# A change to a kernel

A Trainium2 kernel in raw Bass. Each change is traced through the code before it is run; then its result is given, and at the end why.

## The inputs

From the reference program:

~~~python
kernel_name = 'mk_decoder_preln_d1_seqx_r4_d9ed11'
~~~

The reference program's inputs, by name, type and shape:

~~~text
x: float32 [64, 128, 256]
ctx_1024: float32 [64, 128, 256]
L0_attn_qkv_w: float32 [256, 768]
L0_attn_qkv_b: float32 [768]
L0_attn_rq_w: float32 [256, 64]
L0_attn_rq_b: float32 [64]
L0_attn_rkv_w: float32 [256, 128]
L0_attn_rkv_b: float32 [128]
L0_attn_rout_w: float32 [64, 256]
L0_attn_rout_b: float32 [256]
L0_attn_out_w: float32 [256, 256]
L0_attn_out_b: float32 [256]
L0_attn_gl_w: float32 [16, 1]
L0_attn_gr_w: float32 [16, 1]
L0_xattn_Wq: float32 [256, 256]
L0_xattn_bq: float32 [256]
L0_xattn_Wk: float32 [256, 256]
L0_xattn_bk: float32 [256]
L0_xattn_Wv: float32 [256, 256]
L0_xattn_bv: float32 [256]
L0_xattn_gamma: float32 [256]
L0_xattn_beta: float32 [256]
L0_ffn_slot_init: float32 [64, 256]
L0_ffn_slot_scale: float32 [64, 1]
L0_ffn_w1: float32 [128, 512]
L0_ffn_b1: float32 [128]
L0_ffn_w2: float32 [64, 128]
L0_ffn_b2: float32 [64]
L0_ffn_gru_wih: float32 [768, 256]
L0_ffn_gru_whh: float32 [768, 256]
L0_ffn_gru_bih: float32 [768]
L0_ffn_gru_bhh: float32 [768]
L0_ffn_wv: float32 [256, 256]
L0_ffn_bv: float32 [256]
L0_ffn_wo: float32 [256, 256]
L0_ffn_bo: float32 [256]
L0_ffn_tau: float32 [1]
~~~

## The kernel

This version passes the check below. Parts that the changes do not touch are left out, as marked.

~~~python
from contextlib import ExitStack
import concourse.bass as bass
from concourse import mybir
F32 = mybir.dt.float32
BF16 = mybir.dt.bfloat16
ALU = mybir.AluOpType
ACT = mybir.ActivationFunctionType
AX = mybir.AxisListType
B, S, D = 64, 128, 256
C = D // 128
H, HD = 16, 16
LH, LAT = 4, S // 2
HW = 32
ONE = HD + 1
VW = H * (HD + 1)
NPAIR = B // 2
PT = 2 * S
GROUPS = 8
NPROD = 6
SPLIT = NPROD * HD
STACK = SPLIT + 2
# ... lines 22 to 28 stand in the diff
class At:
    def __init__(self, i, off, by=2):
        self.i, self.off, self.by = i, off, by
    @property
    def row(self):
        return self.i * (2 * self.by) + 2 * self.off
    @property
    def par(self):
        return self.off % 2
    def back(self, k=1):
        return At(self.i, self.off - k, self.by)
    @property
    def real(self):
        return not isinstance(self.i, int) or 0 <= self.off < NPAIR
    @property
    def last(self):
        return isinstance(self.i, int) and self.off == NPAIR - 1
    def count(self, per, k):
        return self.i * (self.by * per) + (self.off * per + k)
    def turn(self, per, k):
        return self.i * (self.by // 2 * per) + (self.off // 2 * per + k)
def wait(eng, sem, value):
    if isinstance(value, int) and value <= 0:
        return
    eng.wait_ge(sem, value)
def pairs(eng, step, last, ahead=0, by=2):
    for k in range(2 * by):
        step(At(0, k))
    with eng.Fori(0, (NPAIR - 2 * by - ahead * by) // by) as i:
        for k in range(by):
            step(At(i, 2 * by + k, by))
    for k in range(NPAIR - ahead * by, NPAIR + last):
        step(At(0, k))
def decoder(nc, a, out):
    with ExitStack() as ctx:
        def sem(name):
            return ctx.enter_context(nc.semaphore(name))
        def sb(name, shape, dt=F32):
            return ctx.enter_context(nc.sbuf_tensor(name, shape, dt))
        score_banks = ctx.enter_context(nc.psum_tensor("score_banks", [128, 4, 512], F32))
        bank = [score_banks[:, b, :] for b in range(4)]
        bank += [ctx.enter_context(nc.psum_tensor(f"bank{b}", [128, 512], F32)) for b in range(4, 8)]
        x_sb = sb("x_sb", [128, B, D])
        ident = sb("ident", [128, 128])
        ident_bf = sb("ident_bf", [128, 128], BF16)
        with ExitStack() as kept:
            cross = CrossWeights(nc, kept)
            with ExitStack() as scope:
                attentions(nc, scope, sem, a, bank, x_sb, ident, ident_bf, cross)
            with ExitStack() as scope:
                cross_attention(nc, scope, sem, a, score_banks, bank, x_sb, ident, ident_bf, cross)
        with ExitStack() as scope:
            slots(nc, scope, sem, a, out, bank, x_sb, ident)
class CrossWeights:
    def __init__(self, nc, scope):
        def sb(name, shape, dt=F32):
            return scope.enter_context(nc.sbuf_tensor(name, shape, dt))
        self.w_qk = sb("w_qk_b", [128, C, 4, 128])
        self.b_qk = sb("b_qk_b", [128, 4])
        self.w_v = sb("w_v_b", [128, C, D])
        self.b_v = sb("b_v_b", [128, D])
        self.gamma = sb("gamma", [128, D])
        self.beta = sb("beta", [128, D])
        self.mask = sb("mask_b", [128, 4, 128], BF16)
        self.row_half = sb("row_half", [128, 2])
        self.b_k = sb("b_k_half", [128, 2, 2])
        self.pick_f = sb("pick_f", [128, 4])
        self.pick = sb("pick", [128, 4, 128], BF16)
        self.minus_half = sb("minus_half", [128, 2])
        self.eps = sb("eps", [128, 2])
def attentions(nc, scope, sem, a, bank, x_sb, ident, ident_bf, cross):
    def sb(name, shape, dt=F32):
        return scope.enter_context(nc.sbuf_tensor(name, shape, dt))
    w_qk = [sb("w_qk_a", [128, C, 4, 128]), cross.w_qk]
    b_qk = [sb("b_qk_a", [128, 4]), cross.b_qk]
    w_v = [sb("w_v_a", [128, C, VW + LH * HD]), cross.w_v]
    b_v = [sb("b_v_a", [128, VW + LH * HD]), cross.b_v]
# ... lines 106 to 112 left out
    gamma, beta = cross.gamma, cross.beta
    ones_sq = sb("ones_sq", [128, 128])
    mask = [sb("mask_a", [128, 4, 128], BF16), cross.mask]
# ... lines 116 to 125 left out
    minus_half, eps = cross.minus_half, cross.eps
# ... lines 127 to 174 left out
    made, made_v = sem("consts_made_pool"), sem("consts_made_dve")
    def by_head(x):
        return x.rearrange("p (h n) -> p h n", n=HD + 1)
    with nc.Block() as block:
# ... lines 179 to 183 left out
        rows = [(b_v[0][:, VW:], a["attn_v_b"][D:]), (b_v[1], a["xattn_v_b"]), (b_out, a["attn_out_b"]),
# ... lines 185 to 187 left out
        gate_loads += [(by_head(b_v[0][:, 0:VW])[:, :, 0:HD],
# ... lines 189 to 191 left out
                       (w_rout[HD:HD + 1, 0:D], a["attn_rout_b"].unsqueeze(0))]
        gate_loads += [(w_rout[HW * h:HW * h + HD, 0:D], a["attn_rout_w"][HD * h:HD * h + HD, :]) for h in range(LH)]
        by_row = a["xattn_qk_b"].rearrange("(d hh) g -> hh d g", hh=H // 2)
        @block.sync
        def _(sp):
            sp.dma_start(x_sb[:, 0:4, :], a["x"].rearrange("s p d -> p s d")[:, 0:4, :]).then_inc(loaded, 16)
            sp.wait_ge(made_v, 1)
            for tile, src in gate_loads:
                sp.dma_start(tile[:], src).then_inc(gate_loaded, 16)
            sp.dma_start(qk_f[:], a["xattn_qk_w"].rearrange("p c g n -> p (c g n)")
                         .rearrange("p (a n) -> p a n", a=4)).then_inc(cross_loaded, 16)
            for hh in range(H // 2):
                sp.dma_start(cross.b_qk[HD * hh:HD * hh + HD, :], by_row[hh]).then_inc(cross_loaded, 16)
            for tile, src in loads:
                sp.dma_start(tile[:], src).then_inc(loaded, 16)
            for tile, src in rows:
                sp.dma_start(tile[:], src.partition_broadcast(128)).then_inc(loaded, 16)
            sp.wait_ge(gate_loaded, 16 * len(gate_loads))
            sp.wait_ge(loaded, 16 * (1 + len(loads) + len(rows)))
        @block.vector
        def _(dve):
            nc.vector.memset(w_rout[:], 0.0).then_inc(made_v, 1)
            for t in range(2):
                nc.vector.memset(v_heads[t][:], 0.0).then_inc(made_v, 1)
                nc.vector.memset(rv_heads[t][:], 0.0).then_inc(made_v, 1)
            nc.vector.memset(lat_rows[:], 0.5).then_inc(made_v, 1)
            nc.vector.memset(lat_f[:], 0.0).then_inc(made_v, 1)
            dve.wait_ge(made_v, 7)
            nc.vector.memset(k_stack[0][SPLIT:STACK, :, :], 1.0).then_inc(made_v, 1)
            for t in range(2):
                nc.vector.memset(v_heads[t][:, :, :, ONE:ONE + 1], 1.0).then_inc(made_v, 1)
            nc.vector.memset(lat_rows[0:2, :], 0.0).then_inc(made_v, 1)
            dve.wait_ge(gate_loaded, 16 * len(gate_loads))
            terms = [(w_v[0][:, :, 0:VW].rearrange("p c (h n) -> p c h n", n=HD + 1), gate_l, tmp[0][:]),
                     (by_head(b_v[0][:, 0:VW]).unsqueeze(1), gate_l, tmp[1][:, 0:1, :])]
            for w, g, products in terms:
                n = w.shape[1]
                nc.vector.tensor_tensor(products.rearrange("p c (h n) -> p c h n", n=HD), w[:, :, :, 0:HD],
                                        g[:].unsqueeze(1).unsqueeze(1).to_broadcast([128, n, H, HD]),
                                        ALU.mult).then_inc(made_v, 1)
            nc.vector.tensor_tensor(tmp[1][:, 1, :].rearrange("p (h n) -> p h n", n=HD),
                                    w_rout[:, 0:D].rearrange("p (h n) -> p h n", n=HD),
                                    gate_r[:].unsqueeze(1).to_broadcast([128, H, HD]), ALU.mult).then_inc(made_v, 1)
            dve.wait_ge(made_v, 14)
            for w, g, products in terms:
                nc.vector.tensor_reduce(w[:, :, :, HD], products.rearrange("p c (h n) -> p c h n", n=HD), AX.X,
                                        ALU.add).then_inc(made_v, 1)
            nc.vector.tensor_reduce(w_rout[:, D:], tmp[1][:, 1, :].rearrange("p (h n) -> p h n", n=HD), AX.X,
                                    ALU.add).then_inc(made_v, 1)
            dve.wait_ge(made_v, 17)
            dve.wait_ge(made, 6)
            nc.vector.tensor_reduce(cross.row_half[:], ident[:].rearrange("p (i s d) -> p s i d", s=2, d=HD), AX.XY,
                                    ALU.add).then_inc(cross_made, 1)
            nc.vector.tensor_reduce(cross.pick_f[:],
                                    ident[:].rearrange("p (i u j) -> p j u i", i=4, j=4)[:, :, 0:2, :], AX.XY,
                                    ALU.add).then_inc(cross_made, 1)
            dve.wait_ge(cross_loaded, 16 * (1 + H // 2))
            nc.vector.tensor_copy(cross.w_qk[:].rearrange("p c g (hh d) -> p (c g) hh d", d=HD),
                                  qk_f[:].rearrange("p a n -> p (a n)")
                                  .rearrange("p (a d hh) -> p a hh d", a=4 * C, hh=H // 2)).then_inc(cross_made, 1)
            dve.wait_ge(cross_made, 3)
            nc.vector.tensor_tensor(cross.b_k[:], cross.b_qk[:, 2:4].unsqueeze(1).to_broadcast([128, 2, 2]),
                                    cross.row_half[:].unsqueeze(2).to_broadcast([128, 2, 2]),
                                    ALU.mult).then_inc(cross_made, 1)
            nc.vector.tensor_copy(cross.pick[:], cross.pick_f[:].unsqueeze(2).to_broadcast([128, 4, 128])
                                  ).then_inc(cross_made, 1)
            dve.wait_ge(cross_made, 5)
        @block.gpsimd
        def _(pool):
            nc.gpsimd.memset(minus_half[:], -0.5)
            nc.gpsimd.memset(ones_sq[:], 1.0).then_inc(made, 1)
            nc.gpsimd.memset(mask[0][:], 0.0).then_inc(made, 1)
            nc.gpsimd.memset(mask[1][:], 0.0).then_inc(made, 1)
            nc.gpsimd.memset(mask_lat[:], 0.0).then_inc(made, 1)
            nc.gpsimd.memset(eps[:], LN_EPS).then_inc(made, 1)
            pool.wait_ge(made, 5)
            nc.gpsimd.affine_select(out=ident[:], in_=ones_sq[:], pattern=[[-1, 128]], compare_op=ALU.is_equal,
# ... lines 269 to 279 stand in the diff
            pool.wait_ge(made, MADE - 1)
            nc.gpsimd.memset(k_stack[1][SPLIT:STACK, :, :], 1.0).then_inc(made, 1)
            pool.wait_ge(made, MADE)
    attn_phase(nc, sem, locals(), local=True)
def attn_phase(nc, sem, t, local):
    ph = 0 if local else 1
    P = "ab"[ph]
    a, bank, x_sb, ident, ident_bf = t["a"], t["bank"], t["x_sb"], t["ident"], t["ident_bf"]
    var_eps, minus_half, eps, pool_turn, sp_turn = (
        t[k] for k in ("var_eps", "minus_half", "eps", "pool_turn", "sp_turn"))
    out_stats, out_moments, out_var_eps, out_rstd = (
        t[k] for k in ("out_stats", "out_moments", "out_var_eps", "out_rstd"))
    (ctx_in, stats, moments, rstd, xn, xn_t, ctx_t, qk_f, qk_rest, qk_part, lat_f, lat_raw, lat_rest, lat_part) = (
        t[k] for k in ("ctx_in", "stats", "moments", "rstd", "xn", "xn_t", "ctx_t", "qk_f", "qk_rest", "qk_part",
                       "lat_f", "lat_raw", "lat_rest", "lat_part"))
    (q_stack, k_stack, rq_stack, rk_stack, v_heads, rv_heads, v_raw, neg_max, max_part, max_t, probs_t, av_t) = (
        t[k] for k in ("q_stack", "k_stack", "rq_stack", "rk_stack", "v_heads", "rv_heads", "v_raw", "neg_max",
                       "max_part", "max_t", "probs_t", "av_t"))
    (sums, inv, attn, lat_max, lat_s, lat_p, lat_sum, lat_inv, lat_w, lat_pd, lat_pt, lat_out, remote, remote_g) = (
        t[k] for k in ("sums", "inv", "attn", "lat_max", "lat_s", "lat_p", "lat_sum", "lat_inv", "lat_w", "lat_pd",
                       "lat_pt", "lat_out", "remote", "remote_g"))
    (tmp, z_local, z_remote, gate_z, gate_t, gate, mix_t, x_bias, q_tok, lat_rows) = (
        t[k] for k in ("tmp", "z_local", "z_remote", "gate_z", "gate_t", "gate", "mix_t", "x_bias", "q_tok", "lat_rows"))
    w_qk, b_qk, w_v, b_v, mask = (t[k][ph] for k in ("w_qk", "b_qk", "w_v", "b_v", "mask"))
    w_lat, b_lat, w_rout, w_out, b_out, gamma, beta, mask_lat = (
        t[k] for k in ("w_lat", "b_lat", "w_rout", "w_out", "b_out", "gamma", "beta", "mask_lat"))
    tr_bank, proj_bank, score_bank, av_bank, back_bank, out_bank = (
        bank[0], bank[1:3], bank[3:5], bank[5], bank[6], bank[7])
    v_bank = (tr_bank, proj_bank[0]) if local else (out_bank, tr_bank)
    only_local = """lat_filled lat_evac lat_ready ls_filled lmax_done lsub_done lexp_done lsum_step lp_ready
        lpT_filled lpT_ready lo_filled lo_ready remote_filled remote_ready z_in z_ready tanh_ready
        gate_ready mixed mixT_filled mixT_ready out_filled xb_ready""".split()
    only_context = "ctxT_filled ctxT_ready v_relu qT_filled qT_ready sum_ready norm_ready norm_step norm_eps norm_scaled".split()
    def s(name):
        return None if name in (only_context if local else only_local) else sem(f"{P}_{name}")
    x_loaded = [s(f"x_loaded{i}") for i in range(2)]
    ln_step, xn_ready = s("ln_step"), s("xn_ready")
    ln_eps, ln_scaled = s("ln_eps"), s("ln_scaled")
    norm_eps, norm_scaled = s("norm_eps"), s("norm_scaled")
    xnT_filled, xnT_ready = s("xnT_filled"), s("xnT_ready")
    ctxT_filled, ctxT_ready = s("ctxT_filled"), s("ctxT_ready")
    q_filled, k_filled, q_ready, k_ready = s("q_filled"), s("k_filled"), s("q_ready"), s("k_ready")
    lat_filled, lat_evac, lat_ready = s("lat_filled"), s("lat_evac"), s("lat_ready")
    v_filled, v_ready, v_relu = s("v_filled"), s("v_ready"), s("v_relu")
    part_step = s("part_step")
    stacked = [s(f"stacked{i}") for i in range(2)]
    lat_stacked = [s(f"lat_stacked{i}") if local else None for i in range(2)]
    max_stacked = [s(f"max_stacked{i}") for i in range(2)]
    sc_filled, max_done = s("sc_filled"), s("max_done")
    max_step = s("max_step")
    maxT_filled, maxT_ready = s("maxT_filled"), s("maxT_ready")
    sct_filled, exp_done, masked = s("sct_filled"), s("exp_done"), s("masked")
    av_filled, av_ready = s("av_filled"), s("av_ready")
    back_filled, sum_step, attn_ready = s("back_filled"), s("sum_step"), s("attn_ready")
    ls_filled, lmax_done, lsub_done, lexp_done = s("ls_filled"), s("lmax_done"), s("lsub_done"), s("lexp_done")
    lsum_step, lp_ready = s("lsum_step"), s("lp_ready")
    lpT_filled, lpT_ready, lo_filled, lo_ready = s("lpT_filled"), s("lpT_ready"), s("lo_filled"), s("lo_ready")
    remote_filled, remote_ready = s("remote_filled"), s("remote_ready")
    mix_step, z_in, z_ready, tanh_ready, gate_ready = (
        s("mix_step"), s("z_in"), s("z_ready"), s("tanh_ready"), s("gate_ready"))
    mixed, mixT_filled, mixT_ready = s("mixed"), s("mixT_filled"), s("mixT_ready")
    out_filled, xb_ready, x_done = s("out_filled"), s("xb_ready"), s("x_done")
    qT_filled, qT_ready = s("qT_filled"), s("qT_ready")
    sum_ready, norm_ready, norm_step = s("sum_ready"), s("norm_ready"), s("norm_step")
    STEPS = 3 * 2 + (4 if local else 0)
    STACKED = 16 * NPROD * 2
    source = (a["x"] if local else a["ctx"]).rearrange("s p d -> p s d")
    CAME = 16 if local else 0
    EARLY = 2
    LAG = 2 if local else 3
    with nc.Block() as block:
        @block.sync
        def _(sp):
            def load(at):
# ... lines 354 to 363 left out
            def step(at):
                p = at.par
                wait(sp, av_filled, at.count(GROUPS, -GROUPS))
                if at.off >= 2:
                    sp.sem_inc(sp_turn, 1)
# ... lines 369 to 372 left out
                for what, part in order:
# ... lines 374 to 378 left out
                    for j in range(NPROD):
                        rows = slice(HD * j, HD * j + HD)
# ... lines 381 to 384 left out
                        if what == "q" and Q_PART[j] == part:
                            sp.dma_start(q_stack[p][rows, :, :], qk_part[part][:, 0:2, :]).then_inc(stacked[p], 16)
                        if what == "k" and K_PART[j] == part:
                            sp.dma_start(k_stack[p][rows, :, :], qk_part[part][:, 2:4, :]).then_inc(stacked[p], 16)
                        if what == "lat" and Q_PART[j] == part:
                            sp.dma_start(rq_stack[p][rows, :, :], lat_part[part][0:64, :]).then_inc(lat_stacked[p], 16)
                        if what == "lat" and K_PART[j] == part:
                            sp.dma_start(rk_stack[p][rows, :, :],
# ... lines 393 to 407 left out
        def _(pe):
# ... lines 409 to 470 left out
            def scores(at, g):
# ... lines 472 to 478 left out
                pe.matmul(dst[:], ident_bf[:], mask[:].rearrange("p j k -> p (j k)"), start=True, stop=False,
                          skip_group_check=True)
                for j in range(4):
                    mm = pe.matmul(dst[:, 128 * j:128 * j + 128], q_stack[at.par][0:SPLIT, h0 + j, S * tt:S * tt + S],
                                   k_stack[at.par][0:SPLIT, h0 + j, S * tt:S * tt + S],
                                   start=False, stop=(j == 3), skip_group_check=True)
                mm.then_inc(sc_filled, 1)
            def max_transpose(at):
# ... lines 487 to 489 left out
                for tt in range(2):
                    mm = pe.transpose(dst[0:2 * H, S * tt:S * tt + S],
                                      max_part[:, tt, :, :].rearrange("p a h -> p (a h)"), ident_bf[:])
                mm.then_inc(maxT_filled, 1)
            def lat_scores(at, tt):
# ... lines 495 to 498 left out
                pe.matmul(dst, ident_bf[:], mask_lat[:].rearrange("p h l -> p (h l)"), start=True, stop=False,
                          skip_group_check=True)
                for h in range(LH):
                    mm = pe.matmul(dst[:, LAT * h:LAT * h + LAT], rq_stack[at.par][0:SPLIT, h, S * tt:S * tt + S],
                                   rk_stack[at.par][0:SPLIT, h, LAT * tt:LAT * tt + LAT],
                                   start=False, stop=(h == LH - 1), skip_group_check=True)
# ... lines 505 to 519 left out
            def lat_values(at):
                pe.wait_ge(lpT_ready, at.count(2, 2))
                pe.wait_ge(v_ready, at.count(2, 2))
                for tt in range(2):
                    for h in range(LH):
                        mm = pe.matmul(tr_bank[HW * h:HW * h + HW, S * tt:S * tt + S],
                                       rv_heads[at.par][:, tt, h, :], lat_pt[tt][:, h, :], start=True, stop=True,
                                       skip_group_check=True)
                mm.then_inc(lo_filled, 1)
            def remote_out(at):
                pe.wait_ge(lo_ready, at.count(1, 1))
                for tt in range(2):
                    pe.matmul(out_bank[:, D * tt:D * tt + D], lat_out[:, S * tt:S * tt + S], w_rout[:, 0:D],
                              start=True, stop=True, skip_group_check=True)
                for tt in range(2):
                    mm = pe.matmul(tr_bank[:, PT + H * tt:PT + H * tt + H], lat_out[:, S * tt:S * tt + S], w_rout[:, D:],
                                   start=True, stop=True, skip_group_check=True)
                mm.then_inc(remote_filled, 1)
            def scores_t(at, g):
# ... lines 539 to 545 left out
                for j in range(4):
                    mm = pe.matmul(dst[:, 128 * j:128 * j + 128], k_stack[at.par][0:STACK, h0 + j, S * tt:S * tt + S],
                                   q_stack[at.par][0:STACK, h0 + j, S * tt:S * tt + S],
                                   start=True, stop=True, skip_group_check=True)
                mm.then_inc(sct_filled, 1)
            def values(at, g):
# ... lines 552 to 557 left out
                for j in range(4):
                    mm = pe.matmul(av_bank[HW * j:HW * j + HW, 128 * (g % 4):128 * (g % 4) + 128],
                                   v_heads[at.par][:, tt, h0 + j, :], probs_t[g % 4][:, j, :],
                                   start=True, stop=True, skip_group_check=True)
# ... lines 562 to 583 left out
            def project_out(at):
                pe.wait_ge(mixT_ready, at.count(1, 1))
                pe.wait_ge(remote_ready, at.count(1, 1))
                for tt in range(2):
                    for c in range(C):
                        mm = pe.matmul(out_bank[:, D * tt:D * tt + D], mix_t[:, tt, c, :], w_out[:, c, :],
                                       start=(c == 0), stop=(c == C - 1), skip_group_check=True)
# ... lines 591 to 783 left out
        def _(dve):
# ... lines 785 to 820 left out
            def normalise(at, tt):
# ... lines 822 to 832 left out
                nc.vector.tensor_tensor(attn[:, tt, :].rearrange("p (h n) -> p h n", n=HD), src[:, :, 0:HD],
                                        inv[:, tt, :].unsqueeze(2).to_broadcast([128, H, HD]),
# ... lines 835 to 883 left out
            def lat_center(at):
# ... lines 885 to 890 left out
                nc.vector.tensor_tensor(lat_s[:].rearrange("p t h l -> p (t h) l"), src,
                                        lat_max[:].rearrange("p t h -> p (t h)").unsqueeze(2)
                                        .to_broadcast([128, 2 * LH, LAT]), ALU.subtract).then_inc(lsub_done, 1)
# ... lines 894 to 970 left out
        def _(pool):
# ... lines 972 to 980 left out
            def mask_weights(at, g):
                pool.wait_ge(exp_done, at.count(GROUPS, g + 1))
                pool.sem_inc(pool_turn, 1)
                pt = probs_t[g % 4]
                nc.gpsimd.affine_select(out=pt[:], in_=pt[:], pattern=[[0, 4], [1, 128]], compare_op=ALU.is_ge,
                                        fill=0.0, base=-1 if local else 0, channel_multiplier=-1).then_inc(masked, 1)
            def heads(x):
                return x[:].rearrange("p t (h n) -> p (t h) n", n=HD)
            def bias_x(at):
                wait(pool, x_done, at.count(1, 0))
                nc.gpsimd.tensor_tensor(x_bias[:], x_pair(at), b_out[:].unsqueeze(1).to_broadcast([128, 2, D]),
# ... lines 992 to 997 left out
            def mix(at):
                pool.wait_ge(mix_step, at.count(2, 1))
                pool.wait_ge(gate_ready, at.count(1, 1))
                nc.gpsimd.tensor_tensor(heads(tmp[0]), heads(tmp[2]),
                                        gate[:].rearrange("p t h -> p (t h)").unsqueeze(2)
                                        .to_broadcast([128, 2 * H, HD]), ALU.mult).then_inc(mix_step, 1)
# ... lines 1004 to 1013 left out
            def scale_normed(at):
                pool.wait_ge(norm_ready, at.count(1, 1))
                nc.gpsimd.tensor_tensor(tmp[2][:], tmp[1][:], gamma[:].unsqueeze(1).to_broadcast([128, 2, D]),
                                        ALU.mult).then_inc(mix_step, 1)
                pool.wait_ge(mix_step, at.count(2, 1))
                nc.gpsimd.tensor_tensor(tmp[3][:], tmp[2][:], beta[:].unsqueeze(1).to_broadcast([128, 2, D]),
# ... lines 1020 to 1022 left out
            def lat_weights(at):
                pool.wait_ge(lsum_step, at.count(3, 3))
                wait(pool, lpT_filled, at.count(2, 0))
                nc.gpsimd.tensor_tensor(
                    lat_pd[:].rearrange("p t h l r -> p (t h) l r"),
                    lat_p[:].rearrange("p t h l -> p (t h) l").unsqueeze(3).to_broadcast([128, 2 * LH, LAT, 2]),
                    lat_w[:].rearrange("p t h -> p (t h)").unsqueeze(2).unsqueeze(3)
                    .to_broadcast([128, 2 * LH, LAT, 2]), ALU.mult).then_inc(lp_ready, 1)
            def step(at):
                prev, old = at.back(), at.back(2)
                between = {}
                second = At(at.i, at.off + 2)
                if local:
                    if old.real:
                        less_remote(old)
                        mix(old)
                        bias_x(old)
                else:
                    if old.real:
                        add_normed(old)
                    if old.real:
                        out_deviation(old)
                if local and prev.real:
                    between[2] = lambda: lat_weights(prev)
                for g in range(GROUPS):
                    if g in between:
                        between[g]()
                    if prev.real:
                        mask_weights(prev, g)
                if not local and old.real:
                    scale_normed(old)
                if at.real and second.real:
                    x_deviation(second)
            x_deviation(At(0, 0))
            x_deviation(At(0, 1))
            pairs(pool, step, 2, ahead=1)
def cross_attention(nc, scope, sem, a, score_banks, bank, x_sb, ident, ident_bf, cross):
    def sb(name, shape, dt=F32):
        return scope.enter_context(nc.sbuf_tensor("c_" + name, shape, dt))
    def s(name):
        return sem("c_" + name)
    ctx_in = [sb(f"ctx_in{i}", [128, 2, D]) for i in range(2)]
    stats = sb("stats", [128, 2, 6])
    moments = sb("moments", [128, 2, 2])
    var_eps = sb("var_eps", [128, 2])
    rstd = sb("rstd", [128, 2])
    out_stats = sb("out_stats", [128, 2, 6])
    out_moments = sb("out_moments", [128, 2, 2])
    out_var_eps = sb("out_var_eps", [128, 2])
    out_rstd = sb("out_rstd", [128, 2])
    xn = sb("xn", [128, 2, D])
    xn_t = sb("xn_t", [128, C, PT])
    ctx_t = sb("ctx_t", [128, C, PT])
    q_f = [sb(f"q_f{i}", [128, 2, PT]) for i in range(2)]
    k_z = [[sb(f"k_z{i}_{half}", [128, 2, PT]) for half in range(2)] for i in range(2)]
    v_raw = sb("v_raw", [128, 2, D])
    v_heads = [sb(f"v_heads{i}", [128, 2, H, HW]) for i in range(2)]
    q_tok = [sb(f"q_tok{i}", [128, 2, D]) for i in range(2)]
    neg_max = sb("neg_max", [128, 2, H])
    max_part = sb("max_part", [128, 2, 128], BF16)
    max_t = sb("max_t", [128, 2, 128], BF16)
    probs_t = [sb(f"probs_t{i}", [128, H, 128]) for i in range(2)]
    av_t = [sb(f"av_t{i}", [128, 4, 128]) for i in range(2)]
    sums = sb("sums", [128, 2, H])
    inv = sb("inv", [128, 2, H])
    attn = sb("attn", [128, 2, D])
    summed = sb("summed", [128, 2, D])
    normed = sb("normed", [128, 2, D])
    scaled = sb("scaled", [128, 2, D])
    shifted = sb("shifted", [128, 2, D])
    k_bank, q_bank, av_bank, back_bank = bank[4:8]
    v_bank, ctxT_bank, xT_bank, maxT_bank, qT_bank = k_bank, k_bank, q_bank, av_bank, back_bank
    all_scores = score_banks[:].rearrange("p b n -> p (b n)").rearrange("p (h k) -> p h k", k=128)
    set_up = s("set_up")
    ctx_loaded = [s(f"ctx_loaded{i}") for i in range(2)]
    ln_step, ln_eps, ln_scaled, xn_ready = s("ln_step"), s("ln_eps"), s("ln_scaled"), s("xn_ready")
    xnT_filled, xnT_ready, ctxT_filled, ctxT_ready = s("xnT_filled"), s("xnT_ready"), s("ctxT_filled"), s("ctxT_ready")
    q_filled, q_ready, k_filled, k_ready = s("q_filled"), s("q_ready"), s("k_filled"), s("k_ready")
    v_filled, v_ready, v_relu = s("v_filled"), s("v_ready"), s("v_relu")
    qT_filled, qT_ready = s("qT_filled"), s("qT_ready")
    sc_filled, max_done, max_step = s("sc_filled"), s("max_done"), s("max_step")
    maxT_filled, maxT_ready = s("maxT_filled"), s("maxT_ready")
    sct_filled, exp_done, masked = s("sct_filled"), s("exp_done"), s("masked")
    av_filled, av_ready, back_filled = s("av_filled"), s("av_ready"), s("back_filled")
# ... lines 1107 to 1112 stand in the diff
        return not isinstance(at.i, int) or at.off + 1 < NPAIR
    with nc.Block() as block:
        @block.sync
        def _(sp):
            def load(at):
                wait(sp, ctxT_filled, at.count(1, -1))
                wait(sp, ctx_loaded[at.par], at.turn(16, 0))
                sp.dma_start(ctx_in[at.par][:], source[:, bass.ds(at.row, 2), :]).then_inc(ctx_loaded[at.par], 16)
            def step(at):
                if at.back(-2).real:
                    load(at.back(-2))
            load(At(0, 0))
            load(At(0, 1))
            pairs(sp, step, TAIL, ahead=1)
        @block.tensor
        def _(pe):
            def transpose_x(at):
                pe.wait_ge(xn_ready, at.count(1, 1))
                wait(pe, q_ready, at.count(1, 0))
                for tt in range(2):
                    for c in range(C):
                        mm = pe.transpose(xT_bank[:, c * PT + tt * S:c * PT + tt * S + S],
                                          xn[:, tt, 128 * c:128 * c + 128], ident[:])
                mm.then_inc(xnT_filled, 1)
            def transpose_ctx(at):
                pe.wait_ge(ctx_loaded[at.par], at.turn(16, 16))
                wait(pe, v_ready, at.count(1, 0))
                for tt in range(2):
                    for c in range(C):
                        mm = pe.transpose(ctxT_bank[:, c * PT + tt * S:c * PT + tt * S + S],
                                          ctx_in[at.par][:, tt, 128 * c:128 * c + 128], ident[:])
                mm.then_inc(ctxT_filled, 1)
            def project(dst, first, src):
                for e in range(2):
                    for c in range(C):
                        mm = pe.matmul(dst[:, e * PT:e * PT + PT], cross.w_qk[:, c, first + e, :], src[:, c, :],
                                       start=(c == 0), stop=(c == C - 1), skip_group_check=True)
                return mm
            def project_k(at):
                pe.wait_ge(ctxT_ready, at.count(1, 1))
                project(k_bank, 2, ctx_t).then_inc(k_filled, 1)
            def project_q(at):
                pe.wait_ge(xnT_ready, at.count(1, 1))
                project(q_bank, 0, xn_t).then_inc(q_filled, 1)
            def project_v(at):
                pe.wait_ge(k_ready, at.count(1, 1))
                for tt in range(2):
                    for c in range(C):
                        mm = pe.matmul(v_bank[:, D * tt:D * tt + D], ctx_t[:, c, S * tt:S * tt + S], cross.w_v[:, c, :],
                                       start=(c == 0), stop=(c == C - 1), skip_group_check=True)
                mm.then_inc(v_filled, 1)
            def transpose_q(at):
                pe.wait_ge(q_ready, at.count(1, 1))
                wait(pe, attn_ready, at.count(2, -2))
                for tt in range(2):
                    for e in range(2):
                        mm = pe.transpose(qT_bank[:, D * tt + 128 * e:D * tt + 128 * e + 128],
                                          q_f[at.par][:, e, S * tt:S * tt + S], ident[:])
                mm.then_inc(qT_filled, 1)
            def group(i):
                return slice(32 * i, 32 * i + 32)
            def slot(i, j):
                return score_banks[:, i, 128 * j:128 * j + 128]
            def scores(at, tt):
                if tt == 0:
                    pe.wait_ge(q_ready, at.count(1, 1))
# ... lines 1179 to 1189 stand in the diff
                        mm = pe.matmul(slot(i, j), q_f[at.par][group(i), j % 2, toks],
                                       k_z[at.par][j // 2][group(i), j % 2, toks],
                                       start=False, stop=(j == 3), skip_group_check=True)
                mm.then_inc(sc_filled, 1)
            def max_transpose(at, tt):
                pe.wait_ge(max_step, at.count(4, 2 * tt + 2))
                if tt == 0:
                    wait(pe, av_ready, at.count(2, 0))
                else:
                    pe.wait_ge(maxT_ready, at.count(2, 1))
                pe.transpose(maxT_bank[:].bitcast(BF16)[:, 0:128], max_part[:, tt, :],
                             ident_bf[:]).then_inc(maxT_filled, 1)
            def scores_t(at, tt):
                if tt == 0:
                    pe.wait_ge(max_done, at.count(2, 2))
                pe.wait_ge(maxT_ready, at.count(2, tt + 1))
                toks = slice(S * tt, S * tt + S)
                for j in range(4):
                    for i in range(4):
                        if tt == 1 and j == 0:
                            pe.wait_ge(exp_done, at.count(8, i + 1))
                        pe.matmul(slot(i, j), k_z[at.par][j // 2][group(i), j % 2, toks],
                                  q_f[at.par][group(i), j % 2, toks], start=True, stop=False, skip_group_check=True)
                    for i in range(4):
                        mm = pe.matmul(slot(i, j), cross.pick[group(i), j, :], max_t[group(i), tt, :],
                                       start=False, stop=True, skip_group_check=True)
                mm.then_inc(sct_filled, 1)
            def values(at, tt):
                if tt == 0:
                    pe.wait_ge(v_relu, at.count(1, 1))
                    pe.wait_ge(maxT_ready, at.count(2, 2))
                else:
                    pe.wait_ge(av_ready, at.count(2, 1))
                for h in range(H):
                    g, j = h // 4, h % 4
                    if j == 0:
                        pe.wait_ge(masked, at.count(8, 4 * tt + g + 1))
                    mm = pe.matmul(av_bank[HW * j:HW * j + HW, 128 * g:128 * g + 128], v_heads[at.par][:, tt, h, :],
                                   probs_t[tt][:, h, :], start=True, stop=True, skip_group_check=True)
                mm.then_inc(av_filled, 1)
            def back(at, tt):
                pe.wait_ge(av_ready, at.count(2, tt + 1))
                if tt == 0:
                    pe.wait_ge(qT_ready, at.count(1, 2 if more(at) else 1))
                else:
                    pe.wait_ge(attn_ready, at.count(2, 1))
                for g in range(4):
                    mm = pe.transpose(back_bank[:, 128 * g:128 * g + 128], av_t[tt][:, g, :], ident[:])
                mm.then_inc(back_filled, 1)
            def step(at):
                prev, old, following = at.back(), at.back(2), at.back(-1)
                if prev.real:
                    scores(prev, 0)
                if old.real:
                    back(old, 0)
                    values(old, 1)
                if at.real:
                    project_k(at)
                if prev.real:
                    scores(prev, 1)
                    max_transpose(prev, 0)
                if old.real:
                    back(old, 1)
                if at.real:
                    project_q(at)
                if prev.real:
                    scores_t(prev, 0)
                if at.real:
                    project_v(at)
                if prev.real:
                    max_transpose(prev, 1)
                if at.real:
                    transpose_q(at)
                if prev.real:
                    scores_t(prev, 1)
# ... lines 1265 to 1274 left out
        def _(act):
# ... lines 1276 to 1285 left out
            def evac_k(at):
                act.wait_ge(k_filled, at.count(1, 1))
                wait(act, sct_filled, at.count(2, -2))
                for half in range(2):
                    for e in range(2):
                        ins = nc.scalar.activation(k_z[at.par][half][:, e, :], k_bank[:, e * PT:e * PT + PT], ACT.Relu,
                                                   bias=cross.b_k[:, half, e:e + 1],
                                                   scale=cross.row_half[:, half:half + 1])
                ins.then_inc(k_ready, 1)
            def evac_q(at):
                act.wait_ge(q_filled, at.count(1, 1))
                wait(act, sct_filled, at.count(2, -2))
                for e in range(2):
                    ins = nc.scalar.activation(q_f[at.par][:, e, :], q_bank[:, e * PT:e * PT + PT], ACT.Relu,
                                               bias=cross.b_qk[:, e:e + 1])
# ... lines 1301 to 1319 left out
            def exp(at, tt):
                act.wait_ge(sct_filled, at.count(2, tt + 1))
                wait(act, av_filled, at.count(2, tt - 1))
                for g in range(4):
                    nc.scalar.activation(probs_t[tt][:, 4 * g:4 * g + 4, :].rearrange("p j q -> p (j q)"),
                                         score_banks[:, g, :], ACT.Exp, scale=SCALE).then_inc(exp_done, 1)
# ... lines 1326 to 1357 left out
        def _(dve):
# ... lines 1359 to 1392 left out
            def bias_v(at):
                dve.wait_ge(v_filled, at.count(1, 1))
                wait(dve, v_relu, at.count(1, 0))
                nc.vector.tensor_tensor(v_raw[:], v_bank[:].rearrange("p (t d) -> p t d", t=2),
                                        cross.b_v[:].unsqueeze(1).to_broadcast([128, 2, D]), ALU.add).then_inc(v_ready, 1)
            def normalise(at, tt):
# ... lines 1399 to 1405 left out
                nc.vector.tensor_tensor(attn[:, tt, :].rearrange("p (h n) -> p h n", n=HD), src[:, :, 0:HD],
                                        inv[:, tt, :].unsqueeze(2).to_broadcast([128, H, HD]),
# ... lines 1408 to 1462 left out
        def _(pool):
            def x_pair(at):
                return x_sb[:, bass.ds(at.row, 2), :]
            def one_over_deviation(at, moments, var_eps, rstd, step, with_eps, done):
                pool.wait_ge(step, at.count(2, 2))
                nc.gpsimd.tensor_tensor(var_eps[:], moments[:, :, 1], cross.eps[:], ALU.add).then_inc(with_eps, 1)
                pool.wait_ge(with_eps, at.count(1, 1))
                nc.gpsimd.tensor_tensor(rstd[:], var_eps[:], cross.minus_half[:], ALU.pow).then_inc(done, 1)
# ... lines 1471 to 1474 left out
            def mask_weights(at, tt):
                for g in range(4):
                    pool.wait_ge(exp_done, at.count(8, 4 * tt + g + 1))
                    pool.sem_inc(pool_turn, 1)
                    heads = probs_t[tt][:, 4 * g:4 * g + 4, :]
                    nc.gpsimd.affine_select(out=heads, in_=heads, pattern=[[0, 4], [1, 128]], compare_op=ALU.is_ge,
                                            fill=0.0, base=0, channel_multiplier=-1).then_inc(masked, 1)
# ... lines 1482 to 1486 left out
            def scale_normed(at):
                pool.wait_ge(norm_ready, at.count(1, 1))
                nc.gpsimd.tensor_tensor(scaled[:], normed[:], cross.gamma[:].unsqueeze(1).to_broadcast([128, 2, D]),
                                        ALU.mult).then_inc(shift_step, 1)
                pool.wait_ge(shift_step, at.count(2, 1))
                nc.gpsimd.tensor_tensor(shifted[:], scaled[:], cross.beta[:].unsqueeze(1).to_broadcast([128, 2, D]),
# ... lines 1493 to 1512 left out
def slots(nc, scope, sem, a, out, bank, x_sb, ident):
    def sb(name, shape, dt=F32):
        return scope.enter_context(nc.sbuf_tensor(name, shape, dt))
# ... lines 1516 to 1588 left out
    with nc.Block() as block:
        loads = [(w1, a["ffn_w1"]), (b1, a["ffn_b1"]), (w2, a["ffn_w2"]), (w_ih, a["ffn_w_ih"]), (w_hh, a["ffn_w_hh"]),
                 (wv, a["ffn_wv"]), (wo, a["ffn_wo"]), (bv, a["ffn_bv"])]
        rows = [(b2, a["ffn_b2"]), (tau, a["ffn_tau"]), (b_ih, a["ffn_b_ih"]), (b_hh, a["ffn_b_hh"]), (b_o, a["ffn_bo"])]
        @block.sync
        def _(sp):
            for tile, src in loads:
                sp.dma_start(tile[:], src).then_inc(loaded, 16)
            for tile, src in rows:
# ... lines 1598 to 1602 left out
            sp.wait_ge(loaded, 16 * (len(loads) + len(rows) + 4))
        @block.vector
        def _(dve):
# ... lines 1606 to 1610 left out
            dve.wait_ge(loaded, 16 * (len(loads) + len(rows) + 4))
            nc.vector.tensor_scalar(slot0[:], slot_init[:], slot_scale[:, 0:1], None, ALU.mult).then_inc(prep_v, 1)
            nc.vector.tensor_copy(bv_cols[:], bv[:].unsqueeze(2).to_broadcast([128, C, 128])).then_inc(prep_v, 1)
# ... lines 1614 to 1639 left out
        def _(pe):
# ... lines 1641 to 1644 left out
            for c in range(C):
                mm = pe.matmul(bank[1][:, c:c + 1], slot0[0:SLOTS, 128 * c:128 * c + 128], mean_w[:],
                               start=True, stop=True, skip_group_check=True)
# ... lines 1648 to 1656 left out
            for d in range(C):
                for c in range(C):
                    pe.matmul(bank[5][:, D * d:D * d + D], wv[:, c, 128 * d:128 * d + 128], wo[:, c, :],
                              start=(c == 0), stop=(c == C - 1), skip_group_check=True)
# ... lines 1661 to 1665 left out
    def s(name):
        return sem(f"f_{name}")
# ... lines 1668 to 1681 left out
    with nc.Block() as block:
# ... lines 1683 to 1693 left out
        def _(pe):
            def slot_inputs(at):
                pe.wait_ge(alpha_ready, at.count(2, 2))
                wait(pe, giT_ready, at.count(1, 0))
                for tt in range(2):
                    half = slice(SLOTS * tt, SLOTS * tt + SLOTS)
                    mm = pe.matmul(in_bank[half, 0:XW], alpha[at.par][:, tt, half], xn[at.off % BY][:, tt, :],
                                   start=True, stop=True, skip_group_check=True)
                mm.then_inc(in_filled, 1)
            def route(at):
                pe.wait_ge(hid_ready, at.count(1, 1))
                wait(pe, logit_ready, at.count(1, 0))
                for tt in range(2):
                    mm = pe.matmul(logit_bank[:, SLOTS * tt:SLOTS * tt + SLOTS], h_t[:, S * tt:S * tt + S], w2[:],
                                   start=True, stop=True, skip_group_check=True)
# ... lines 1709 to 1752 left out
            def give_out(at):
# ... lines 1754 to 1756 left out
                for tt in range(2):
                    mm = pe.matmul(out_bank[:, D * tt:D * tt + D], alpha_t[at.off % BY][:, tt, :], slot_val[:],
                                   start=True, stop=True, skip_group_check=True)
# ... lines 1760 to 1813 left out
        def _(dve):
# ... lines 1815 to 1843 left out
            def route_logits(at):
                dve.wait_ge(logit_filled, at.count(1, 1))
                wait(dve, exp_ready, at.count(1, 0))
                nc.vector.scalar_tensor_tensor(logits[:], logit_bank[:, 0:2 * SLOTS].rearrange("p (t n) -> p t n", t=2),
                                               inv_tau[:, 0:1], b2[:].unsqueeze(1).to_broadcast([128, 2, SLOTS]),
# ... lines 1849 to 1940 left out
        def _(pool):
# ... lines 1942 to 1956 left out
            def bias_x(at):
                wait(pool, y_ready, at.count(1, 0))
                nc.gpsimd.tensor_tensor(x_bias[:], x_sb[:, bass.ds(at.row, 2), :],
                                        b_o[:].unsqueeze(1).to_broadcast([128, 2, D]), ALU.add).then_inc(xb_ready, 1)
# ... lines 1961 to 2027 left out
~~~

## The check

Each version is built for the chip and then run in the instruction-level simulator with its race detector on. The run must end, and the outputs must be finite and agree with the reference within bounds. A version can fail by a data race, a semaphore race, a deadlock, NaN or inf, wrong values, a read of memory that it has not written, or a refusal by the build. The simulator fills memory that was never written with NaN and refuses most reads of bytes that still belong to an earlier tile.

## Change 1, to the kernel above

~~~diff
--- before.py
+++ after.py
@@ -22,7 +22,7 @@
 SLOTS, TOPK = 64, 8
 LN_EPS = 1e-5
 NEG = -1e30
-MADE = 13
+MADE = 16
 SCALE = float(HD) ** -0.5
 Q_PART = (0, 0, 1, 1, 0, 2)
 K_PART = (0, 1, 0, 1, 2, 0)
@@ -269,11 +269,15 @@
                                     fill=0.0, base=0, channel_multiplier=1).then_inc(made, 1)
             nc.gpsimd.affine_select(out=mask[0][:], in_=mask[0][:], pattern=[[0, 4], [-1, 128]], compare_op=ALU.is_ge,
                                     fill=NEG, base=-1, channel_multiplier=1).then_inc(made, 1)
-            nc.gpsimd.affine_select(out=mask[1][:], in_=mask[1][:], pattern=[[0, 4], [-1, 128]], compare_op=ALU.is_ge,
-                                    fill=NEG, base=0, channel_multiplier=1).then_inc(made, 1)
+            for r in range(4):
+                pool.wait_ge(made, 7 + r)
+                rows = mask[1][32 * r:32 * r + 32]
+                nc.gpsimd.affine_select(out=rows, in_=rows, pattern=[[32, 4], [-1, 128]], compare_op=ALU.is_ge,
+                                        fill=NEG, base=0, channel_multiplier=1).then_inc(made, 1)
+            pool.wait_ge(made, 11)
             nc.gpsimd.affine_select(out=mask_lat[:], in_=mask_lat[:], pattern=[[0, LH], [-2, LAT]], compare_op=ALU.is_ge,
                                     fill=NEG, base=-2, channel_multiplier=1).then_inc(made, 1)
-            pool.wait_ge(made, 9)
+            pool.wait_ge(made, 12)
             nc.gpsimd.memset(mask[0][0:1, :, 0:1], 0.0).then_inc(made, 1)
             nc.gpsimd.memset(mask_lat[0:2, :, 0:1], 0.0).then_inc(made, 1)
             nc.gpsimd.tensor_copy(ident_bf[:], ident[:]).then_inc(made, 1)
@@ -1107,6 +1111,7 @@
     sum_step, attn_ready, sum_ready = s("sum_step"), s("attn_ready"), s("sum_ready")
     norm_step, norm_eps, norm_scaled, norm_ready = s("norm_step"), s("norm_eps"), s("norm_scaled"), s("norm_ready")
     shift_step, x_done, pool_turn = s("shift_step"), s("x_done"), s("pool_turn")
+    pe_turn = s("pe_turn")
     source = a["ctx"].rearrange("s p d -> p s d")
     TAIL = 3
     def more(at):
@@ -1179,11 +1184,16 @@
                     pe.wait_ge(k_ready, at.count(1, 1))
                 else:
                     pe.wait_ge(max_done, at.count(2, 1))
+                    pe.sem_inc(pe_turn, 1)
                 for i in range(4):
                     if tt == 0:
                         wait(pe, exp_done, at.count(8, i - 3))
-                    pe.matmul(score_banks[:, i, :], ident_bf[:], cross.mask[:].rearrange("p j k -> p (j k)"),
-                              start=True, stop=False, skip_group_check=True)
+                        pe.sem_inc(pe_turn, 1)
+                    for c in range(4):
+                        rows = group((i + c) % 4)
+                        pe.matmul(score_banks[group(c), i, :].rearrange("p (j k) -> p j k", j=4), ident_bf[rows, rows],
+                                  cross.mask[rows, c, :].unsqueeze(1).to_broadcast([32, 4, 128]),
+                                  start=True, stop=False, skip_group_check=True)
                 toks = slice(S * tt, S * tt + S)
                 for j in range(4):
                     for i in range(4):
~~~

### Trace

1. The hunks in order.
 - `MADE` goes from 13 to 16. It counts the semaphore `made`.
 - The Pool set-up builds `mask[1]` (`cross.mask`, [128, 4, 128] bf16) by four selects on 32-partition slices with waits 7+r. The later waits become 11 and 12.
 - A semaphore `pe_turn` is added in `cross_attention`.
 - `scores` adds `pe.sem_inc(pe_turn, 1)` after its waits. It replaces one 128-row mask matmul per score bank by four 32x32-tile matmuls, with rows `group((i + c) % 4)` and output partitions `group(c)`.

2. Counting `made`. Five incrementing memsets give 5, `ident` gives 6 and `mask[0]` gives 7.
 - The loop waits 7, 8, 9, 10 and leaves 8, 9, 10, 11. `wait_ge(made, 11)` follows, and `mask_lat` gives 12.
 - `wait_ge(made, 12)` then stands before two memsets and a copy, which give 13, 14, 15. `MADE - 1` = 15 is met.
 - The `k_stack[1]` memset gives 16, and the last wait is 16.
 - Every new wait equals the total issued so far, so no subset of increments can meet it early. The DVE's `dve.wait_ge(made, 6)` sits below all of the changed part.

3. Are the Pool slices legal, and do they read written bytes? `memset(mask[1][:], 0.0)` is among the five covered by `pool.wait_ge(made, 5)`. Each slice starts at 0, 32, 64 or 96 and is selected in place, so each Q7 core touches only its own partitions. Inside the function `rows` is a local name, so the outer list `rows` read by the sync function is untouched. Closed.

4. What does the mask hold now? The pattern `[[32, 4], [-1, 128]]` with base 0 and multiplier 1 keeps 0 where p + 32c - k >= 0 and fills NEG elsewhere.
 - With p counted from the slice start, `mask[32r+p, c, k]` is the causal row of query 32c+p, the same for every r.
 - If p were the absolute partition, slices r = 1..3 would be wrong. The Trainium skill does not say which. The remaining risk is that counting, since `base=0` for all r relies on the slice start.

5. The algebra of one tile, i=1, c=3: rows = group(0). `ident_bf[0:32, 0:32]` is the 32x32 identity, and the moving operand is `mask[0:32, 3, :]` repeated four times. The output partition 96+m gets mask[m, 3, k], the causal row of query 96+m.
 - For i=0, c=0 the rows are 0..31, and the output is queries 0..31.
 - For i=3, c=1 the rows are group(0), and the output partitions are 32..63 with plane 1.
 - A diagonal block of `ident_bf` is an identity for any r, so all sixteen agree with the old mask. NEG in bf16 is multiplied by 1 or 0 as before.

6. Shapes. The output `score_banks[group(c), i, :]` is [32, 512] viewed as [32, 4, 128]: one bank, 512 fp32. The moving AP is 32 partitions by 4 by 128 with a zero step in a free dimension. Partitions come from dim 0 only, as required. The stationary and moving operands share the partitions `rows`, and tile (32r, 32c) matches the operand starts. Closed as legal.

7. `start=True` flags. Does one tile's clear destroy another's bits? The Trainium skill's PSUM page says that `first_mm` clears the whole bank on only the quadrants written. Tile c writes quadrant c alone, so four clears in bank i hit four quadrants. Every quadrant then has all 512 columns set before the score matmuls with `start=False` add to them. Closed.

8. Do the tiles still wait for the readers of the bank?
 - For tt=0, i, the wait is `exp_done >= count(8, i-3)`: for pair 1, values 5..8, the previous pair's tt=1 exps. For pair 0 the waits are non-positive and skipped.
 - For tt=1, `max_done >= count(2, 1)`.
 - A wait riding only on tile c=0 might not hold tiles in other row groups. The `sem_inc` between the wait and the tiles is the sequencer's own instruction, so the wait is passed before any tile is pushed.
 - `pe_turn` is waited on nowhere in the printed lines and rises 5 per pair, so it adds no deadlock.

9. Different row tiles in one bank. Bank i receives tiles from row groups (i+c)%4, each in its own quadrant. The skill's measured collision is two row tiles of one tiling mode in one bank x quadrant, and here no two mask tiles share one. The page also quotes AWS that different row tiles cannot use one bank at once, while different column tiles can. These tiles differ in both, so the quadrant reading is the one that fits, though not certainly.

10. Mask against score, the sharper question. `slot(i, j)` is written over all four quadrants by row group i, and three of the mask tiles of bank i came from other row groups. Can score (j=0, i) overlap them?
 - The final round i=3 uses (3, c0 -> row 3), (c1 -> row 0), (c2 -> row 1), (c3 -> row 2).
 - Score i=0 needs row group 0, so it follows mask (3, c1). Bank 0's tiles began at least ten tiles earlier, with the same 512 columns, so they end before it.
 - Score i=1 needs row group 1, so it follows mask (3, c2). Score i=2 follows mask (3, c3), the last tile issued.
 - Score i=3 starts after score i=2, and so after every mask of bank 3.
 - The tensor engine page states that matmuls start and complete in program order. No semaphore stands between mask and score.

11. Later users. `max_done` waits on `sc_filled`, incremented by the last score matmul. The masks end before it by program order, so a reader sees complete data. `scores_t` keeps row group i in bank i and waits `max_done` and `exp_done`. Nothing there moved.

12. Build limits. One more semaphore is added; the left-out part of `slots` cannot be counted. No SBUF grows.

13. Weighing. The counts, the values and the accumulation bits agree with the old result. If there is a failure, the first candidate is a PSUM conflict reported between row tiles of one bank (step 10). The second is wrong values from the slice partition index (step 4). The riskiest access is the mask tile of a foreign row group in bank i before `slot(i, j)`. The forecast is a pass, with real doubt left on the row-tile conflict.

Verdict before the run: it passes the check (chance of passing: 60 in 100).

### Result

The version passed the check. It also gave the right result on a Trainium2 chip.

## Why change 1 passed

A near version failed with a data race:

~~~text
RaceCondition: Serialization hazard (Pool instruction with Q7 core 2 reading SBUF partitions 32-47 then Pool instruction with Q7 core 0 reading SBUF partitions 32-47): the earlier instruction is Pool instruction #13 and engine Pool is only synchronized with Pool instructions through #10 when the current instruction issues; two Q7 cores both reading, or both writing, the same 16 SBUF partitions at the same time can corrupt data and hang the Pool engine (seen on trn2 hardware). Make the Pool engine wait for the earlier instruction's completion before it issues the current one.
Earlier instruction:
[cut]
~~~

From that version to this one:

~~~diff
--- before.py
+++ after.py
@@ -23,5 +23,5 @@
 LN_EPS = 1e-5
 NEG = -1e30
-MADE = 13
+MADE = 16
 SCALE = float(HD) ** -0.5
 Q_PART = (0, 0, 1, 1, 0, 2)
@@ -271,11 +271,12 @@
                                     fill=NEG, base=-1, channel_multiplier=1).then_inc(made, 1)
             for r in range(4):
+                pool.wait_ge(made, 7 + r)
                 rows = mask[1][32 * r:32 * r + 32]
-                sel = nc.gpsimd.affine_select(out=rows, in_=rows, pattern=[[32, 4], [-1, 128]], compare_op=ALU.is_ge,
-                                              fill=NEG, base=0, channel_multiplier=1)
-            sel.then_inc(made, 1)
+                nc.gpsimd.affine_select(out=rows, in_=rows, pattern=[[32, 4], [-1, 128]], compare_op=ALU.is_ge,
+                                        fill=NEG, base=0, channel_multiplier=1).then_inc(made, 1)
+            pool.wait_ge(made, 11)
             nc.gpsimd.affine_select(out=mask_lat[:], in_=mask_lat[:], pattern=[[0, LH], [-2, LAT]], compare_op=ALU.is_ge,
                                     fill=NEG, base=-2, channel_multiplier=1).then_inc(made, 1)
-            pool.wait_ge(made, 9)
+            pool.wait_ge(made, 12)
             nc.gpsimd.memset(mask[0][0:1, :, 0:1], 0.0).then_inc(made, 1)
             nc.gpsimd.memset(mask_lat[0:2, :, 0:1], 0.0).then_inc(made, 1)
@@ -1111,4 +1112,5 @@
     norm_step, norm_eps, norm_scaled, norm_ready = s("norm_step"), s("norm_eps"), s("norm_scaled"), s("norm_ready")
     shift_step, x_done, pool_turn = s("shift_step"), s("x_done"), s("pool_turn")
+    pe_turn = s("pe_turn")
     source = a["ctx"].rearrange("s p d -> p s d")
     TAIL = 3
@@ -1183,7 +1185,9 @@
                 else:
                     pe.wait_ge(max_done, at.count(2, 1))
+                    pe.sem_inc(pe_turn, 1)
                 for i in range(4):
                     if tt == 0:
                         wait(pe, exp_done, at.count(8, i - 3))
+                        pe.sem_inc(pe_turn, 1)
                     for c in range(4):
                         rows = group((i + c) % 4)
~~~

The weak place is the Pool set-up. Q7 cores are counted from an operand's start partition, so a 32-partition slice at 32, 64 or 96 runs on cores 0 and 1, while a 128-partition select serves partitions 32-47 with core 2. Two cores then share 16 partitions, and Pool issue order does not separate them.

`pool.wait_ge(made, 7 + r)` makes each slice issue only after the earlier selects complete, because every slice now has its own `.then_inc(made, 1)`. `pool.wait_ge(made, 11)` does the same before the 128-partition `mask_lat` select, which follows the slice at 96.

The near version has no wait in the loop, and one increment after it. Its message names core 2, then core 0, both reading partitions 32-47. The slice is r = 1, the only one starting at 32. The earlier one must be wider than a slice, likely the `mask[0]` select. The rule comes from the message; the GPSIMD page supports that consecutive Pool instructions are no barrier.

The passing kernel had only 128-partition selects there, where each core keeps its own partitions. On the PE side, the mask tiles stay in separate quadrants.

The trace in hindsight. The forecast was right, but its Pool reasoning was not. Step 3 is false: "each Q7 core touches only its own partitions". Cores 0 and 1 serve every slice, so the slice at 32 puts core 0 on partitions that core 2 serves in a full select. Step 2 counted 7 to 10, 11, 12, 15 and 16 correctly, without seeing what the waits prevent. Step 13 therefore named the wrong riskiest access.

Steps 4 and 9 left doubts open: the simulator and chip run showed no row-tile conflict in this program. Step 12 rested on left-out semaphore lists. The five `pe_turn` increments per pair and the bank order in step 10 recount correctly.

To carry over. When a full-partition Pool instruction is split into slices that start at other partitions, map cores from each operand's start and check for a completion wait between neighbours that put different cores on the same 16 partitions.
